# A change to a kernel

A Trainium2 kernel in raw Bass. Each change is traced through the code before it is run; then its result is given, and at the end why.

## The inputs

From the reference program:

~~~python
kernel_name = 'mk_gnn_resnorm_d2_gnn_r8_679d80'
~~~

The reference program's inputs, by name, type and shape:

~~~text
x: float32 [12500, 64]
src: int32 [400000]
dst: int32 [400000]
L0_gnn_W1: float32 [128, 128]
L0_gnn_b1: float32 [128]
L0_gnn_W2: float32 [128, 64]
L0_gnn_b2: float32 [64]
L1_gnn_W1: float32 [64, 64]
L1_gnn_b1: float32 [64]
L1_gnn_W2: float32 [64, 64]
L1_gnn_b2: float32 [64]
~~~

## The kernel

This version passes the check below. Parts that the changes do not touch are left out, as marked.

~~~python
import concourse.bass as bass
from concourse import mybir
from contextlib import ExitStack
P = 128
N_NODES, CH, HID = 12500, 64, 128
N_EDGES = 400000
NBLK = -(-N_NODES // P)
LAST = N_NODES - (NBLK - 1) * P
NC = NBLK * CH
LOGW = 12
W = 1 << LOGW
SORTED = P * W
NODE_BITS = 14
LOW = (1 << NODE_BITS) - 1
REAL = 0x20000000
PAD = 0x30000000
TILES = 16
NCH = -(-N_EDGES // (P * TILES))
NCH += NCH % 2
NT = NCH * TILES
HALF = TILES // 2
GROUPS = TILES // 4
CREDIT = 8
# ... lines 24 to 26 left out
DB = 256
NDB = NBLK * P // DB
# ... lines 29 to 33 left out
SRC_GROUP = 14
PARTS = [9, 9] + [8] * 10
SPLIT = 2048.0
# ... lines 37 to 42 stand in the diff
    ctx = ExitStack()
    with ctx:
        def sb(name, shape, dt):
            return ctx.enter_context(nc.sbuf_tensor(name, shape, dt))
        def sem(name):
            return ctx.enter_context(nc.semaphore(name))
        def dram(name, shape, dt):
            return nc.dram_tensor(name, shape, dt, kind="Internal").ap()
        d_a = dram("table_a", (NBLK * P, HID), f32)
        d_b = dram("table_b", (NBLK * P, HID), f32)
        d_h = dram("table_h", (NBLK * P, CH), f32)
        d_keys = dram("sorted_keys", (SORTED // CH, CH), f32)
        d_sub = dram("sub_heads", (P, CH), f32)
# ... lines 56 to 61 stand in the diff
        X = sb("X", [P, NC], f32)
        NE = N_EDGES // P
        EX = sb("EX", [P, NC], f32)
        HP = sb("HP", [P, NC], f32)
        arena = sb("arena", [P, 2 * W], f32)
        keyb = [arena[:, 0:W], arena[:, W:2 * W]]
        TMP = arena[:, 0:NC]
# ... lines 69 to 80 stand in the diff
        at += BCOLS * P // 2
        one_s = U[:, at:at + 7 * P].bitcast(bf16).rearrange("p (j u n) -> p j u n", j=7, u=2)
        at += 7 * P
        one_d = U[:, at:at + 7 * DB].bitcast(bf16).rearrange("p (j u n) -> p j u n", j=7, u=2)
        assert at + 7 * DB <= 15872
        CT = max(PARTS) * SB * DB // 4
        ct = [U[:, k * CT:(k + 1) * CT].bitcast(mybir.dt.float8e4) for k in range(3)]
# ... lines 88 to 93 stand in the diff
        stage = room[:, 0:PPI * P]
        stageT = room[:, PPI * P:2 * PPI * P]
        sums = room[:, 0:2 * PPI * P]
        R = sb("R", [P, 2, 512], f32)
        S = sb("S", [CH, 2, 512], f32)
        stg = sb("stg", [P, 2, 2 * TILES], i32)
        ident = sb("ident", [P, P], f32)
# ... lines 101 to 104 left out
        w2s = sb("w2s", [HID, CH], f32)
        b1r = sb("b1r", [1, 4 * P], f32)
        ones1 = sb("ones1", [1, P], f32)
        b2b = sb("b2b", [P, CH], f32)
        w_cv = sb("w_cv", [P, 3 * P], f32)
# ... lines 110 to 115 stand in the diff
        qi = sb("qi", [P, NBLK], i32)
        q = qi[:, :].bitcast(f32)
# ... lines 118 to 133 left out
        deg = sb("deg", [P, NBLK], f32)
# ... lines 135 to 138 left out
        iota_i = sb("iota_i", [P, DB], i32)
        iota_r = sb("iota_r", [P, DB], bf16)
        ones_b = sb("ones_b", [P, 1], bf16)
        ones_c = sb("ones_c", [P, 1], f32)
        zrow = sb("zrow", [1, P], bf16)
# ... lines 144 to 149 stand in the diff
        one1 = sb("one1", [1, 1], f32)
        expo = sb("expo", [P, 1], i32)
# ... lines 152 to 155 left out
        ps = ctx.enter_context(nc.psum_tensor("ps", [P, 8, 512], f32))
# ... lines 157 to 164 left out
        keys_out, back_in, masks_out = sem("keys_stored"), sem("heads_loaded"), sem("masks_stored")
        rows1_chosen, rows2_chosen, counts_ready, shifted = (sem(n) for n in (
            "sub_head_rows_chosen", "key_rows_chosen", "counts_ready", "counts_shifted"))
        g_sub, g_key, order_done = sem("sub_heads_gathered"), sem("key_rows_gathered"), sem("order_done")
        gath = [[sem(f"message_rows_gathered_{k}_{h}") for h in range(2)] for k in range(2)]
        gath_cv = [[sem(f"feature_rows_gathered_{k}_{h}") for h in range(2)] for k in range(2)]
        staged_idx = sem("indices_staged")
        t_ready, relu_done, m_ready, scan_done, o_ready, out_copied, out_free = (sem(n) for n in (
            "messages_summed", "relu_done", "columns_ready", "scanned", "rows_turned", "rows_copied", "rows_stored"))
        msk_in = [sem("mask_loaded_0"), sem("mask_loaded_1")]
        outd = [sem("rows_out_0"), sem("rows_out_1")]
        h_staged = sem("conv_nodes_staged")
        g_end, h_ready, h_out = sem("ends_gathered"), sem("features_ready"), sem("features_stored")
        var_ready, deg_ready, rooted = sem("variance_ready"), sem("degree_ready"), sem("rooted")
        shifted_down, exped, sum_ready, logged, out_ready = (sem(n) for n in (
# ... lines 180 to 185 stand in the diff
        cols_made = sem("bucket_numbers_made")
        hot_ready, count_ready, count_copied, count_free = (sem(n) for n in (
            "one_hots_ready", "counts_summed", "counts_copied", "counts_stored"))
        c_out = [sem(f"counts_out_{g}") for g in range(7)]
        deg_summed, degrees_done = sem("degrees_summed"), sem("degrees_done")
        top_ready, top_row, top_one, top_all = (sem(n) for n in (
# ... lines 192 to 196 left out
        passed = {e.engine: sem(f"passed_{n}") for n, e in (("sp", nc.sync), ("pool", nc.gpsimd), ("pe", nc.tensor), ("act", nc.scalar))}
# ... lines 198 to 206 left out
        KEY_BUF = len(plan) % 2
        NTURN = len(turn_from)
        TURNS = [0, NTURN + 1, 2 * NTURN + 1]
# ... lines 210 to 215 stand in the diff
                eng.wait_ge(signal, value)
            eng.sem_inc(passed[eng.engine], 1)
        block = ctx.enter_context(nc.Block())
        @block.sync
        def _(sp):
# ... lines 221 to 246 left out
            def sort_io(k):
# ... lines 248 to 253 left out
                sp.dma_start(headb[:], d_head.rearrange("p o -> (p o)").partition_broadcast(P)).then_inc(back_in, 16)
                if k == 1:
                    later = d_keys.rearrange("a b -> (a b)")[MOST_SAME:MOST_SAME + (P - 1) * W]
                    sp.dma_start(keyb[1 - KEY_BUF][0:P - 1, :], later.rearrange("(p w) -> p w", w=W)).then_inc(back_in, 16)
                else:
                    sp.dma_start(prevk[1:P, :], d_last[0:P - 1, :]).then_inc(back_in, 16)
# ... lines 260 to 282 stand in the diff
                    sp.dma_start(msk[k], cols.partition_broadcast(CH)).then_inc(msk_in[k], 16)
                load(0, 0)
                load(1, 1)
                rows = d_rows.rearrange("(c p k) d -> c p (k d)", p=P, k=TILES)
                with sp.Fori(0, NCH // 2, 1) as i:
                    for k in range(2):
                        c = i * 2 + k
                        g = (chunks_before + c) * GROUPS
                        sp.wait_ge(scan_done, g + (CREDIT + GROUPS))
                        load(c + 2, k)
                        if k == 1:
                            sp.wait_ge(outd[0], (chunks_before + c + 1) * 8)
                            sp.sem_inc(out_free, 1)
                        sp.wait_ge(out_copied, g + (CREDIT + GROUPS))
                        sp.dma_start(rows[bass.ds(c, 1)].rearrange("o p n -> (o p) n"), outr[:, k, :]).then_inc(outd[k], 16)
                    sp.wait_ge(outd[1], (i * 2 + (chunks_before + 2)) * 8)
                    sp.sem_inc(out_free, 1)
                landed = (chunks_before + NCH) * 8 + (chunks_before + NCH) // NCH * 16
                if isinstance(landed, int):
                    sp.wait_ge(msk_in[0], landed)
                    sp.wait_ge(msk_in[1], landed)
# ... lines 304 to 312 stand in the diff
                sort_io(2)
                with sp.Fori(0, 3, 1) as r:
                    sp.wait_ge(h_ready, r + 1)
                    sp.dma_start(d_h.rearrange("(c p) d -> p c d", p=P),
                                 HP[:, :].rearrange("p (c d) -> p c d", d=CH)).then_inc(h_out, 16)
# ... lines 318 to 331 left out
        def _(pool):
# ... lines 333 to 346 left out
            def gather(dst, table, index, signal):
                nc.gpsimd.indirect_dma_start(dst, None, table, bass.IndirectOffsetOnAxis(ap=index, axis=0)).then_inc(signal, 16)
# ... lines 349 to 369 left out
            def pass_gather(chunks_before, lots, width, per):
                with pool.Fori(0, NCH // 2, 1) as i:
                    for k in range(2):
                        c = i * 2 + k
                        used = t_ready if lots == 2 else m_ready
                        pool.wait_ge(used, (chunks_before + c) * GROUPS + (CREDIT - GROUPS))
                        for n in range(lots):
                            lst = (idx_lo[:, bass.ds(c * TILES, TILES)], idx_hi[:, bass.ds(c * TILES, TILES)])[n] \
                                if lots == 2 else idx_lo[:, bass.ds(c * TILES, TILES)]
                            nc.gpsimd.tensor_copy(stg[:, k, n * TILES:(n + 1) * TILES], lst).then_inc(staged_idx, 1)
                        hold(pool, (staged_idx, c * lots + (lots if lots == 2 else per)))
                        for t in range(TILES):
                            for n in range(lots):
                                at = (k * lots + n) * TILES * width + t * width
                                gather(arena[:, at:at + width], ((d_b, d_a)[n] if lots == 2 else d_h),
                                       stg[:, k, n * TILES + t:n * TILES + t + 1],
                                       (gath if lots == 2 else gath_cv)[k][t // HALF])
            def ends(passes):
                stored_rows = passes * NCH + CREDIT
                if isinstance(stored_rows, int):
                    pool.wait_ge(out_free, stored_rows)
                else:
                    hold(pool, (out_free, stored_rows))
# ... lines 393 to 402 stand in the diff
                with pool.Fori(0, 3, 1) as r:
                    hold(pool, (h_out, r * 16 + 16))
                    pass_gather((r + 1) * NCH, 1, CH, r * NCH + (2 * NCH + 1))
                    ends(r + 2)
            with pool.Else():
                pool.wait_ge(flag_ready, 1)
        @block.scalar
        def _(act):
# ... lines 411 to 420 left out
            def odd_banks(k):
                for n in range(NTURN + (k != 1)):
                    for b in range(1, 8, 2):
                        act.wait_ge(turned, 8 * (TURNS[k] + n) + b + 1)
                        if n < NTURN:
                            dst_cols = keyb[1 - turn_from[n]][:, b * 512:(b + 1) * 512]
                            nc.scalar.copy(dst_cols, ps[:, b, :]).then_inc(odd_copied, 1)
                        else:
                            dst_cols = by_tile[:, :, 4 * b:4 * b + 4]
                            nc.scalar.copy(dst_cols, ps[:, b, :].rearrange("p (j q) -> p q j", j=4)).then_inc(odd_copied, 1)
            odd_banks(0)
            odd_banks(1)
            for h in range(2):
# ... lines 434 to 474 stand in the diff
                nc.scalar.activation(dinv[:], e_deg[:], ACT.Sqrt).then_inc(rooted, 1)
                with act.Fori(0, 3, 1) as r:
                    copy_turned(r)
# ... lines 478 to 484 stand in the diff
                with act.Fori(0, 3, 1) as r:
                    copy_turned(r)
                    with act.Fori(0, NDB // SB, 1) as n:
                        act.wait_ge(acc_ready, r * SB + n + 1)
                        nc.scalar.copy(sums, psf[:, 0:SB * DB]).then_inc(acc_copied, 1)
            act.wait_ge(shifted_down, 1)
            nc.scalar.activation(TMP, EX[:], ACT.Exp).then_inc(exped, 1)
# ... lines 492 to 501 left out
        def _(pe):
# ... lines 503 to 519 left out
            def turns(k):
                for n in range(NTURN + (k != 1)):
                    pe.wait_ge(turn_in, TURNS[k] + n + 1)
                    from_buf = keyb[turn_from[n] if n < NTURN else KEY_BUF]
                    for b in range(8):
                        for j in range(4):
                            f = 4 * b + j
                            last = nc.tensor.transpose(ps[:, b, j * P:(j + 1) * P], from_buf[:, f * P:(f + 1) * P], ident[:])
# ... lines 528 to 534 left out
            pe.wait_ge(flag_in, 1)
            nc.tensor.matmul(ps[0:1, 1, 0:1], fl[:, 2:3], ones_c[:], start=True, stop=True).then_inc(flag_in, 1)
            for h in range(2):
                pe.wait_ge(b_shifted, h + 1)
                if h:
                    pe.wait_ge(b_copied, h)
# ... lines 541 to 599 stand in the diff
                    pe.wait_ge(h_staged, r * STEPS + k + 1)
                    for j in range(PPI):
                        last = nc.tensor.transpose(psf[:, j * P:(j + 1) * P], stage[:, j * P:(j + 1) * P], ident[:])
                    last.then_inc(t_turned, 1)
                    pe.wait_ge(t_evac, r * STEPS + k + (STEPS + 1))
                    for j in range(PPI):
# ... lines 606 to 613 stand in the diff
                with pe.Fori(0, 3, 1) as r:
                    project(r)
                    with pe.Fori(0, NCH // 2, 1) as i:
                        for k in range(2):
                            c = i * 2 + k
                            for g in range(GROUPS + 1):
                                if g in (0, GROUPS // 2):
                                    pe.wait_ge(gath_cv[k][g * 2 // GROUPS], (r * (NCH // 2) + i) * (16 * HALF) + 16 * HALF)
                                if g < GROUPS:
                                    G = ((r + 1) * NCH + c) * GROUPS + g
                                    hold(pe, (scan_done, G + (CREDIT - 1)))
                                    for t in range(4):
                                        a = k * TILES * CH + (4 * g + t) * CH
                                        last = nc.tensor.transpose(ps[0:CH, 2 + g % 2, t * P:(t + 1) * P],
# ... lines 628 to 634 stand in the diff
                with pe.Fori(0, 3, 1) as r:
                    project(r)
                    pe.wait_ge(top_ready, r + 1)
                    nc.tensor.transpose(ps[0:1, 4, 0:P], top[:], ident[:]).then_inc(top_row, 1)
                    pe.wait_ge(top_one, r + 1)
                    nc.tensor.matmul(ps[:, 4, 0:1], ones1[:], one1[:], start=True, stop=True).then_inc(top_all, 1)
# ... lines 641 to 664 left out
        def _(dve):
# ... lines 666 to 680 left out
            nc.vector.memset(low_cv[:, 1:2], 0.0)
            dve.wait_ge(made, 9)
# ... lines 683 to 688 stand in the diff
            nc.vector.tensor_scalar(sgn[:, 0:SIGNS - 1], bit[:, 0:SIGNS - 1], -2.0, 1.0, ALU.mult, ALU.add)
            dve.drain()
# ... lines 691 to 693 left out
            for h in range(2):
                hs = slice(h * CH, (h + 1) * CH)
                nc.vector.tensor_copy(w_ab[hs, (2 + h) * P:(3 + h) * P], w1b[hs, :])
                last = nc.vector.tensor_tensor(w_ab[hs, h * P:(h + 1) * P], w_ab[hs, h * P:(h + 1) * P], w1b[hs, :],
# ... lines 698 to 740 left out
            def network(k):
                turn = 0
                for n, (kind, L, d) in enumerate(plan):
# ... lines 744 to 749 left out
                    else:
                        last = network_step(kind, L, d, keyb[n % 2], keyb[(n + 1) % 2])
                        if n + 1 < len(plan) and plan[n + 1][0] == "turn":
                            last.then_inc(turn_in, 1)
                    dve.drain()
                nc.vector.tensor_copy(subh[:], keyb[KEY_BUF].rearrange("p (a b) -> p a b", b=CH)[:, :, 0]).then_inc(heads_ready, 1)
            def segments(k):
                ks, kf = keyb[KEY_BUF], kb_i[1 - KEY_BUF]
                nc.vector.tensor_scalar(kf, kb_i[KEY_BUF], NODE_BITS, None, ALU.logical_shift_right)
                dve.wait_ge(back_in, k * 32 + 32)
                nc.vector.tensor_scalar(prevh[:], prevk[:].bitcast(i32), NODE_BITS, None, ALU.logical_shift_right)
                dve.drain()
# ... lines 762 to 767 stand in the diff
                    nc.vector.tensor_copy(by_tile[:, :, 4 * b:4 * b + 4], ps[:, b, :].rearrange("p (j q) -> p q j", j=4))
                dve.wait_ge(odd_copied, 4 * (TURNS[k] + NTURN + 1))
# ... lines 770 to 772 left out
            def search(k, queries, op):
# ... lines 774 to 777 left out
                rows = HP[:, 0:n * CH].rearrange("p (c d) -> p c d", d=CH)
# ... lines 779 to 805 left out
            def ends(k):
                nc.vector.tensor_scalar(mu[:], cle[:, 1:], -1.0, 0.0, ALU.add, ALU.max)
                dve.drain()
                nc.vector.tensor_copy(e0[:], mu[:])
                dve.drain()
                nc.vector.tensor_scalar(e1[:], e0[:], (SORTED - 1) // (TILES * P) * (TILES * P), None, ALU.bitwise_and)
                nc.vector.tensor_scalar(e2[:], e0[:], P - 1, 4, ALU.bitwise_and, ALU.logical_shift_left)
                nc.vector.tensor_scalar(e3[:], e0[:], 7, TILES - 1, ALU.logical_shift_right, ALU.bitwise_and)
                dve.drain()
                nc.vector.tensor_tensor(e1[:], e1[:], e2[:], ALU.bitwise_or)
                dve.drain()
                nc.vector.tensor_tensor(endr[:], e1[:], e3[:], ALU.bitwise_or)
                dve.wait_ge(shifted, k + 1)
                nc.vector.tensor_tensor(cnt[:], cle[:, 1:], ps[:, 0, 0:NBLK], ALU.subtract)
                dve.drain()
                nc.vector.tensor_scalar(some[:], cnt[:], 0.0, None, ALU.is_gt).then_inc(order_done, 1)
                dve.drain()
# ... lines 823 to 839 left out
            nc.vector.tensor_tensor(mu[:, 0:BCOLS], cle[:, 1:BCOLS + 1], ps[:, 0, 0:BCOLS], ALU.subtract)
            dve.drain()
            nc.vector.tensor_reduce(fl[:, 1:2], mu[:, 0:BCOLS], AX.X, ALU.max)
# ... lines 843 to 849 stand in the diff
            nc.vector.tensor_copy(flag[:], ps[0:1, 1, 0:1]).then_inc(flag_ready, 1)
# ... lines 851 to 854 left out
            nc.vector.tensor_scalar(i2[:, 0:BCOLS], i1[:, 0:BCOLS], 1.0, None, ALU.add).then_inc(starts_ready, 1)
# ... lines 856 to 887 left out
            nc.vector.tensor_scalar(nums, turned_keys, DB - 1, None, ALU.bitwise_and)
            dve.drain()
# ... lines 890 to 921 stand in the diff
                dve.drain()
# ... lines 923 to 930 left out
                nc.vector.tensor_scalar(mu[:], sd[:], 1.0 / CH, EPS, ALU.mult, ALU.add).then_inc(var_ready, 1)
                dve.wait_ge(rooted, n)
                nc.vector.reciprocal(mu[:], sd[:])
# ... lines 934 to 940 stand in the diff
            nc.vector.tensor_tensor(TMP, EX[:], EX[:], ALU.subtract)
            nc.vector.memset(HP[:], 0.0)
# ... lines 943 to 970 left out
            def out_of(r, t, tv, n, inv):
                nc.vector.tensor_tensor(tv, tv, inv, ALU.mult)
                dve.drain()
                nc.vector.tensor_tensor(tv, tv, b_cv[:, bass.ds(r * CH, CH)][:, None, :].to_broadcast([P, n, CH]), ALU.add)
# ... lines 975 to 982 stand in the diff
                network(2)
# ... lines 984 to 1064 left out
~~~

## The check

Each version is built for the chip and then run in the instruction-level simulator with its race detector on. The run must end, and the outputs must be finite and agree with the reference within bounds. A version can fail by a data race, a semaphore race, a deadlock, NaN or inf, wrong values, a read of memory that it has not written, or a refusal by the build. The simulator fills memory that was never written with NaN and refuses most reads of bytes that still belong to an earlier tile.

## Change 1, to the kernel above

~~~diff
--- before.py
+++ after.py
@@ -37,6 +37,7 @@
 PAIRS = NBLK // 2
 PPI = 7
 SIGNS = 8
+WINDOW_END = NBLK * P - P
 def gnn(nc, x, src, dst, w1, b1, w2, b2, cw1, cb1, cw2, cb2, out):
     f32, bf16, i32, f16 = mybir.dt.float32, mybir.dt.bfloat16, mybir.dt.int32, mybir.dt.float16
     ALU, ACT, AX = mybir.AluOpType, mybir.ActivationFunctionType, mybir.AxisListType
@@ -56,6 +57,8 @@
         d_head = dram("heads", (P, 1), f32)
         d_last = dram("last_keys", (P, 1), f32)
         d_keep = dram("keep", (1, SORTED), bf16)
+        d_local = dram("local_sources", (1, SORTED), bf16)
+        d_first = dram("window_firsts", (P, 2), i32)
         d_pen = dram("penalty", (1, SORTED), bf16)
         d_rows = dram("scan_rows", (NT * P, CH), f32)
         d_count = dram("edge_counts", (NDB, P, NBLK * DB // 2), bf16)
@@ -69,12 +72,15 @@
         U = sb("U", [P, 15872], f32)
         idx_lo = U[:, 0:NT].bitcast(i32)
         idx_hi = U[:, NT:2 * NT].bitcast(i32)
+        loc = [U[:, NT + k * TILES * P // 2:NT + (k + 1) * TILES * P // 2].bitcast(bf16) for k in range(2)]
+        one_a = [U[:, NT + TILES * P + k * 512:NT + TILES * P + (k + 1) * 512] for k in range(2)]
         at = 2 * NT
         msk_all = U[:, at:at + TILES * P].bitcast(bf16)
         msk = [msk_all[0:CH, k * TILES * P:(k + 1) * TILES * P] for k in range(2)]
         at += TILES * P
         keep = U[:, at:at + W // 2].bitcast(bf16)
         pen = U[:, at + W // 2:at + W].bitcast(bf16)
+        local = U[:, at + W:at + W + W // 2].bitcast(bf16)
         vS = U[:, at:at + BCOLS * P // 2].bitcast(bf16)
         at += BCOLS * P // 2
         vD = U[:, at:at + BCOLS * P // 2].bitcast(bf16)
@@ -88,6 +94,8 @@
         ct_load = [U[:, k * CT:(k + 1) * CT].bitcast(bf16) for k in range(3)]
         ctile = arena[:, 0:7 * SRC_GROUP * DB // 4].bitcast(mybir.dt.float8e4).rearrange("p (g n) -> p g n", g=7)
         ctile_out = arena[:, 0:7 * SRC_GROUP * DB // 4].bitcast(bf16).rearrange("p (g n) -> p g n", g=7)
+        rows_b = HP[:, 0:2 * TILES * HID].rearrange("p (k t d) -> p k t d", k=2, t=TILES)
+        window = [HP[:, (2 * TILES + k) * HID:(2 * TILES + k + 1) * HID] for k in range(2)]
         parts = arena[:, 0:NC].bitcast(f16).rearrange("p (c n) -> p c n", n=P)
         room = sb("room", [P, 2 * TILES * CH], f32)
         outr = room[:, :].rearrange("p (k n) -> p k n", k=2)
@@ -110,6 +118,7 @@
         b_cv = sb("b_cv", [P, 3 * CH], f32)
         low_cv = sb("low_cv", [P, 3], f32)
         pcol = sb("pcol", [P, 1], i32)
+        pcolf = sb("pcolf", [P, 1], f32)
         bit = sb("bit", [P, SIGNS], i32)
         sgn = sb("sgn", [P, SIGNS], f32)
         flip = sb("flip", [P, SIGNS], f32)
@@ -144,6 +153,9 @@
         orow = sb("orow", [1, 512], bf16)
         join = sb("join", [P, CH], f32)
         fl = sb("fl", [P, 4], f32)
+        win = sb("win", [P, 2], i32)
+        win_top = sb("win_top", [P, 2], i32)
+        firsts = iota_i[0:1, :]
         flag = sb("flag", [1, 1], i32)
         top = sb("top", [P, 1], f32)
         row1 = sb("row1", [1, P], f32)
@@ -180,6 +192,8 @@
             "logits_shifted", "exponentiated", "sum_ready", "logarithm_done", "output_ready"))
         stored = sem("output_stored")
         ex_free = sem("ex_free")
+        firsts_in, one_a_ready = sem("window_firsts_loaded"), sem("one_hot_sources_ready")
+        win_in = [sem("window_loaded_0"), sem("window_loaded_1")]
         flag_in, flag_ready = sem("overflows_found"), sem("path_chosen")
         starts_ready, g_pairs, b_shifted, b_turned, b_copied, b_ready = (sem(n) for n in (
             "bucket_rows_chosen", "bucket_rows_gathered", "buckets_aligned", "buckets_turned", "buckets_copied", "bucket_columns_ready"))
@@ -210,6 +224,12 @@
         QCOLS = [NBLK, BCOLS, NBLK]
         QUERIED = [0, NBLK, NBLK + BCOLS]
         STEPS = PAIRS // PPI
+        FUSED = NCH // NDB
+        PHASES = GROUPS + 2
+        BPAIRS = NBLK // 2
+        def share(c, g):
+            f = c * PHASES + g
+            return range(f * BPAIRS // (FUSED * PHASES), (f + 1) * BPAIRS // (FUSED * PHASES))
         by_tile = keyb[1 - KEY_BUF].rearrange("p (q f) -> p q f", q=P)
         def hold(eng, *waits):
             for signal, value in waits:
@@ -260,23 +280,16 @@
                     sp.wait_ge(masks_ready, k // 2 + 1)
                     rows, t = (d_pen, pen) if k == 0 else (d_keep, keep)
                     sp.dma_start(rows.rearrange("o (p w) -> (o p) w", p=P), t).then_inc(masks_out, 16)
-                    sp.wait_ge(masks_out, k // 2 * 16 + 16)
+                    if k == 0:
+                        sp.dma_start(d_local.rearrange("o (p w) -> (o p) w", p=P), local).then_inc(masks_out, 16)
+                        sp.dma_start(d_first, win[:]).then_inc(masks_out, 16)
+                    sp.wait_ge(masks_out, 48 + k // 2 * 16)
+                    if k == 0:
+                        sp.dma_start(firsts, d_first.rearrange("(o p) k -> o (p k)", o=1)).then_inc(firsts_in, 16)
             sort_io(0)
             sp.wait_ge(order_done, 1)
             load_edges()
             sort_io(1)
-            sp.sem_inc(count_free, CREDIT)
-            with sp.Fori(0, NDB, 1) as d:
-                for g in range(7):
-                    hold(sp, (count_copied, d * 49 + (g * 7 + 7 + CREDIT)))
-                    half = SRC_GROUP * DB // 2
-                    sp.dma_start(d_count[bass.ds(d, 1), :, g * half:(g + 1) * half].rearrange("o p n -> (o p) n"),
-                                 ctile_out[:, g, :]).then_inc(c_out[g], 16)
-                    if g:
-                        sp.wait_ge(c_out[g - 1], d * 16 + 16)
-                        sp.sem_inc(count_free, 1)
-                sp.wait_ge(c_out[6], d * 16 + 16)
-                sp.sem_inc(count_free, 1)
             def pass_io(mask_row, chunks_before):
                 def load(c, k):
                     cols = mask_row[bass.ds(c * (TILES * P), TILES * P)]
@@ -304,9 +317,52 @@
                 else:
                     hold(sp, (msk_in[0], landed), (msk_in[1], landed))
             sp.sem_inc(out_free, CREDIT)
-            pass_io(d_pen[0, :], 0)
+            sp.sem_inc(count_free, CREDIT)
+            sp.wait_ge(firsts_in, 16)
             sp.wait_ge(flag_ready, 1)
+            sp.wait_ge(order_done, 2)
             general = sp.value_load(flag[0:1, 0:1])
+            with sp.If(general > 0):
+                pass_io(d_pen[0, :], 0)
+            with sp.Else():
+                rows = d_rows.rearrange("(c p k) d -> c p (k d)", p=P, k=TILES)
+                def load(c, k):
+                    edges = bass.ds(c * (TILES * P), TILES * P)
+                    first = sp.value_load(firsts[:, bass.ds(c, 1)], min_val=0, max_val=WINDOW_END)
+                    sp.dma_start(msk[k], d_pen[0, edges].partition_broadcast(CH)).then_inc(msk_in[k], 16)
+                    sp.dma_start(loc[k], d_local[0, edges].partition_broadcast(P)).then_inc(win_in[k], 16)
+                    sp.dma_start(window[k], d_a[bass.ds(first, P), :]).then_inc(win_in[k], 16)
+                load(0, 0)
+                load(1, 1)
+                with sp.Fori(0, NDB, 1) as d:
+                    stored_lots = 0
+                    for n in range(FUSED):
+                        c, k = d * FUSED + n, n % 2
+                        g = c * GROUPS
+                        sp.wait_ge(t_ready, g + (CREDIT + GROUPS))
+                        sp.wait_ge(scan_done, g + (CREDIT + GROUPS))
+                        load(c + 2, k)
+                        if n:
+                            sp.wait_ge(outd[1 - k], d * (FUSED * 8) + (n + 1) // 2 * 16)
+                            sp.sem_inc(out_free, 1)
+                        hold(sp, (out_copied, g + (CREDIT + GROUPS)))
+                        sp.dma_start(rows[bass.ds(c, 1)].rearrange("o p n -> (o p) n"), outr[:, k, :]).then_inc(outd[k], 16)
+                        for lot in range(stored_lots, share(n, PHASES - 1).stop // 7):
+                            hold(sp, (count_copied, d * BPAIRS + (lot * 7 + 7 + CREDIT)))
+                            half = SRC_GROUP * DB // 2
+                            sp.dma_start(d_count[bass.ds(d, 1), :, lot * half:(lot + 1) * half].rearrange("o p n -> (o p) n"),
+                                         ctile_out[:, lot, :]).then_inc(c_out[lot], 16)
+                            if lot:
+                                sp.wait_ge(c_out[lot - 1], d * 16 + 16)
+                                sp.sem_inc(count_free, 1)
+                            stored_lots = lot + 1
+                    sp.wait_ge(outd[1], d * (FUSED * 8) + FUSED * 8)
+                    sp.sem_inc(out_free, 1)
+                    sp.wait_ge(c_out[6], d * 16 + 16)
+                    sp.sem_inc(count_free, 1)
+                for k in range(2):
+                    sp.wait_ge(msk_in[k], NCH * 8 + 16)
+                    sp.wait_ge(win_in[k], NCH * 16 + 32)
             with sp.If(general > 0):
                 sp.wait_ge(ex_free, 1)
                 load_edges()
@@ -393,10 +449,20 @@
                 for c in range(NBLK):
                     gather(EX[:, c * CH:(c + 1) * CH], d_rows, endr[:, c:c + 1], g_end)
             pool.wait_ge(order_done, 2)
-            pass_gather(0, 2, HID, 0)
-            ends(1)
             pool.wait_ge(flag_ready, 1)
             general = pool.value_load(flag[0:1, 0:1])
+            with pool.If(general > 0):
+                pass_gather(0, 2, HID, 0)
+            with pool.Else():
+                with pool.Fori(0, NDB, 1) as d:
+                    for n in range(FUSED):
+                        c, k = d * FUSED + n, n % 2
+                        pool.wait_ge(t_ready, c * GROUPS + (CREDIT - GROUPS))
+                        nc.gpsimd.tensor_copy(stg[:, k, 0:TILES], idx_lo[:, bass.ds(c * TILES, TILES)]).then_inc(staged_idx, 1)
+                        hold(pool, (staged_idx, c + 1))
+                        for t in range(TILES):
+                            gather(rows_b[:, k, t, :], d_b, stg[:, k, t:t + 1], gath[k][t // HALF])
+            ends(1)
             with pool.If(general > 0):
                 search_rows(2)
                 pool.wait_ge(order_done, 3)
@@ -434,41 +500,52 @@
                 act.wait_ge(b_turned, h + 1)
                 half = BCOLS // 2 * P
                 nc.scalar.copy(arena[:, h * half:(h + 1) * half], psf[:, 0:half]).then_inc(b_copied, 1)
-            act.wait_ge(b_ready, 1)
-            act.sem_inc(count_copied, CREDIT)
-            with act.Fori(0, NDB, 1) as d:
-                for g in range(7):
-                    act.wait_ge(count_free, d * 7 + (g + 1 + CREDIT - 7))
-                    for j in range(7):
-                        hold(act, (count_ready, d * 49 + (g * 7 + j + 1 + CREDIT)))
-                        nc.scalar.copy(ctile[:, g, j * 512:(j + 1) * 512], ps[:, j, :], saturate=False).then_inc(count_copied, 1)
-            def copy_rows(c, k, g, before):
+            def copy_rows(c, k, g, before, bank):
                 G = (before + c) * GROUPS + g
                 act.wait_ge(o_ready, G + (CREDIT + 1))
                 if g == 0:
                     act.wait_ge(out_free, before + c + (CREDIT - 1))
-                nc.scalar.copy(outr[:, k, g * 4 * CH:(g + 1) * 4 * CH], ps[:, 4 + g % 2, 0:4 * CH]).then_inc(out_copied, 1)
+                nc.scalar.copy(outr[:, k, g * 4 * CH:(g + 1) * 4 * CH], ps[:, bank, 0:4 * CH]).then_inc(out_copied, 1)
             act.sem_inc(relu_done, CREDIT)
             act.sem_inc(out_copied, CREDIT)
-            with act.Fori(0, NCH // 2, 1) as i:
-                for k in range(2):
-                    c = i * 2 + k
-                    for g in range(GROUPS + 2):
-                        if g < GROUPS:
-                            G = c * GROUPS + g
-                            act.wait_ge(t_ready, G + (CREDIT + 1))
-                            act.wait_ge(m_ready, G + (CREDIT - 1))
-                            nc.scalar.activation(R[:, g % 2, :], ps[:, g % 2, :], ACT.Relu).then_inc(relu_done, 1)
-                        if g >= 2:
-                            copy_rows(c, k, g - 2, 0)
+            act.sem_inc(count_copied, CREDIT)
+            def relu(c, g):
+                G = c * GROUPS + g
+                act.wait_ge(t_ready, G + (CREDIT + 1))
+                act.wait_ge(m_ready, G + (CREDIT - 1))
+                nc.scalar.activation(R[:, g % 2, :], ps[:, g % 2, :], ACT.Relu).then_inc(relu_done, 1)
+            act.wait_ge(b_ready, 1)
+            act.wait_ge(flag_ready, 1)
+            general = act.value_load(flag[0:1, 0:1])
+            with act.If(general > 0):
+                with act.Fori(0, NCH // 2, 1) as i:
+                    for k in range(2):
+                        for g in range(PHASES):
+                            if g < GROUPS:
+                                relu(i * 2 + k, g)
+                            if g >= 2:
+                                copy_rows(i * 2 + k, k, g - 2, 0, 4 + g % 2)
+            with act.Else():
+                with act.Fori(0, NDB, 1) as d:
+                    for n in range(FUSED):
+                        c, k = d * FUSED + n, n % 2
+                        for g in range(PHASES):
+                            if g < GROUPS:
+                                relu(c, g)
+                            if g >= 2:
+                                copy_rows(c, k, g - 2, 0, 4)
+                            for m in share(n, g):
+                                if m % 7 == 0:
+                                    act.wait_ge(count_free, d * 7 + (m // 7 + 1 + CREDIT - 7))
+                                hold(act, (count_ready, d * BPAIRS + (m + 1 + CREDIT)))
+                                nc.scalar.copy(ctile[:, m // 7, m % 7 * 512:(m % 7 + 1) * 512], ps[:, 5 + m % 2, :],
+                                               saturate=False).then_inc(count_copied, 1)
             act.wait_ge(var_ready, 1)
             nc.scalar.activation(sd[:], mu[:], ACT.Sqrt).then_inc(rooted, 1)
             def copy_turned(r):
                 with act.Fori(0, STEPS, 1) as k:
                     act.wait_ge(t_turned, r * STEPS + k + (STEPS + 1))
                     nc.scalar.copy(stageT[:], psf[:, 0:PPI * P]).then_inc(t_evac, 1)
-            act.wait_ge(flag_ready, 1)
-            general = act.value_load(flag[0:1, 0:1])
             with act.If(general > 0):
                 odd_banks(2)
                 act.wait_ge(deg_ready, 1)
@@ -478,7 +555,7 @@
                     with act.Fori(0, NCH // 2, 1) as i:
                         for k in range(2):
                             for g in range(GROUPS):
-                                copy_rows(i * 2 + k, k, g, (r + 1) * NCH)
+                                copy_rows(i * 2 + k, k, g, (r + 1) * NCH, 4 + g % 2)
             with act.Else():
                 act.wait_ge(deg_ready, 1)
                 nc.scalar.activation(dinv[:], e_deg[:], ACT.Sqrt).then_inc(rooted, 1)
@@ -541,59 +618,79 @@
                 for c in range(BCOLS // 2):
                     last = nc.tensor.transpose(psf[:, c * P:(c + 1) * P], HP[:, c * 2 * P:c * 2 * P + P], ident[:])
                 last.then_inc(b_turned, 1)
-            pe.wait_ge(b_ready, 1)
-            nc.tensor.matmul(ps[:, 7, 0:NBLK], zrow[:], orow[:, 0:NBLK], start=True, stop=False)
+            pe.wait_ge(order_done, 2)
             pe.sem_inc(count_ready, CREDIT)
-            with pe.Fori(0, NDB, 1) as d:
-                for g in range(7):
-                    for j in range(7):
-                        m = g * 7 + j
-                        pe.wait_ge(hot_ready, d * 49 + (m + 1))
-                        hold(pe, (count_copied, d * 49 + (m + 1 + CREDIT - 7)))
-                        for u in range(2):
-                            for half in range(2):
-                                nc.tensor.matmul(ps[:, 7, bass.ds(d * 2 + half, 1)], one_d[:, j, u, half * P:(half + 1) * P],
-                                                 ones_b[:], start=False, stop=False)
-                            last = nc.tensor.matmul(ps[:, j, u * DB:(u + 1) * DB], one_s[:, j, u, :], one_d[:, j, u, :],
-                                                    start=True, stop=True)
-                        last.then_inc(count_ready, 1)
-            nc.tensor.matmul(ps[:, 7, 0:NBLK], zrow[:], orow[:, 0:NBLK], start=False, stop=True).then_inc(deg_summed, 1)
-            pe.wait_ge(order_done, 2)
             pe.sem_inc(t_ready, CREDIT)
             pe.sem_inc(m_ready, CREDIT)
             pe.sem_inc(o_ready, CREDIT)
-            def sum_messages(c, k, g):
+            def second_product(c, g):
                 G = c * GROUPS + g
-                pe.wait_ge(relu_done, G + (CREDIT - 1))
+                pe.wait_ge(relu_done, G + (CREDIT + 1))
+                pe.wait_ge(scan_done, G + (CREDIT - 1))
+                nc.tensor.matmul(ps[0:CH, 2 + g % 2, :], w2s[:], R[:, g % 2, :], start=True, stop=True).then_inc(m_ready, 1)
+            def rows_back(c, g, before, bank, banks):
+                G = (before + c) * GROUPS + g
+                hold(pe, (scan_done, G + (CREDIT + 1)), (out_copied, G + (CREDIT + 1 - banks)))
                 for t in range(4):
-                    o = ps[:, g % 2, t * P:(t + 1) * P]
-                    for n in range(2):
-                        a = (k * 2 + n) * TILES * HID + (4 * g + t) * HID
-                        last = nc.tensor.matmul(o, arena[:, a:a + HID], ident[:], start=n == 0, stop=n == 1)
-                last.then_inc(t_ready, 1)
-            def rows_back(c, g, before):
-                G = (before + c) * GROUPS + g
-                hold(pe, (scan_done, G + (CREDIT + 1)), (out_copied, G + (CREDIT - 1)))
-                for t in range(4):
-                    last = nc.tensor.transpose(ps[:, 4 + g % 2, t * CH:(t + 1) * CH], S[:, g % 2, t * P:(t + 1) * P],
+                    last = nc.tensor.transpose(ps[:, bank, t * CH:(t + 1) * CH], S[:, g % 2, t * P:(t + 1) * P],
                                                ident[0:CH, 0:CH])
                 last.then_inc(o_ready, 1)
-            with pe.Fori(0, NCH // 2, 1) as i:
-                for k in range(2):
-                    c = i * 2 + k
-                    for g in range(GROUPS + 2):
-                        if g in (0, GROUPS // 2):
-                            pe.wait_ge(gath[k][g * 2 // GROUPS], i * (32 * HALF) + 32 * HALF)
-                        if g < GROUPS:
-                            sum_messages(c, k, g)
-                        if 0 <= g - 1 < GROUPS:
-                            G = c * GROUPS + g - 1
-                            pe.wait_ge(relu_done, G + (CREDIT + 1))
-                            pe.wait_ge(scan_done, G + (CREDIT - 1))
-                            nc.tensor.matmul(ps[0:CH, 2 + (g - 1) % 2, :], w2s[:], R[:, (g - 1) % 2, :],
-                                             start=True, stop=True).then_inc(m_ready, 1)
-                        if g >= 2:
-                            rows_back(c, g - 2, 0)
+            pe.wait_ge(flag_ready, 1)
+            general = pe.value_load(flag[0:1, 0:1])
+            with pe.If(general > 0):
+                with pe.Fori(0, NCH // 2, 1) as i:
+                    for k in range(2):
+                        c = i * 2 + k
+                        for g in range(PHASES):
+                            if g in (0, GROUPS // 2):
+                                pe.wait_ge(gath[k][g * 2 // GROUPS], i * (32 * HALF) + 32 * HALF)
+                            if g < GROUPS:
+                                pe.wait_ge(relu_done, c * GROUPS + (g + CREDIT - 1))
+                                for t in range(4):
+                                    o = ps[:, g % 2, t * P:(t + 1) * P]
+                                    for n in range(2):
+                                        a = (k * 2 + n) * TILES * HID + (4 * g + t) * HID
+                                        last = nc.tensor.matmul(o, arena[:, a:a + HID], ident[:], start=n == 0, stop=n == 1)
+                                last.then_inc(t_ready, 1)
+                            if 0 <= g - 1 < GROUPS:
+                                second_product(c, g - 1)
+                            if g >= 2:
+                                rows_back(c, g - 2, 0, 4 + g % 2, 2)
+            with pe.Else():
+                nc.tensor.matmul(ps[:, 7, 0:NBLK], zrow[:], orow[:, 0:NBLK], start=True, stop=False)
+                with pe.Fori(0, NDB, 1) as d:
+                    for n in range(FUSED):
+                        c, k = d * FUSED + n, n % 2
+                        for g in range(PHASES):
+                            if g < GROUPS:
+                                G = c * GROUPS + g
+                                pe.wait_ge(relu_done, G + (CREDIT - 1))
+                                if g == 0:
+                                    pe.wait_ge(win_in[k], d * (FUSED * 16) + (n // 2 + 1) * 32)
+                                hold(pe, (one_a_ready, G + 1))
+                                nc.tensor.matmul(ps[:, g % 2, :], window[k], one_a[g % 2], start=True, stop=False)
+                                if g in (0, GROUPS // 2):
+                                    hold(pe, (gath[k][g * 2 // GROUPS], d * (FUSED * 8 * HALF) + (n // 2 + 1) * 16 * HALF))
+                                for t in range(4):
+                                    last = nc.tensor.matmul(ps[:, g % 2, t * P:(t + 1) * P], rows_b[:, k, 4 * g + t, :],
+                                                            ident[:], start=False, stop=t == 3)
+                                last.then_inc(t_ready, 1)
+                            if 0 <= g - 1 < GROUPS:
+                                second_product(c, g - 1)
+                            if g >= 2:
+                                rows_back(c, g - 2, 0, 4, 1)
+                            for m in share(n, g):
+                                pe.wait_ge(hot_ready, d * BPAIRS + (m + 1))
+                                hold(pe, (count_copied, d * BPAIRS + (CREDIT + max(m - 1, 0))))
+                                for u in range(2):
+                                    for half in range(2):
+                                        nc.tensor.matmul(ps[:, 7, bass.ds(d * 2 + half, 1)],
+                                                         one_d[:, m % 7, u, half * P:(half + 1) * P],
+                                                         ones_b[:], start=False, stop=False)
+                                    last = nc.tensor.matmul(ps[:, 5 + m % 2, u * DB:(u + 1) * DB], one_s[:, m % 7, u, :],
+                                                            one_d[:, m % 7, u, :], start=True, stop=True)
+                                last.then_inc(count_ready, 1)
+                nc.tensor.matmul(ps[:, 7, 0:NBLK], zrow[:], orow[:, 0:NBLK], start=False, stop=True).then_inc(deg_summed, 1)
             pe.wait_ge(ld_cw, 144)
             def project(r):
                 with pe.Fori(0, STEPS, 1) as k:
@@ -606,8 +703,6 @@
                         last = nc.tensor.matmul(psf[:, 1024 + j * P:1024 + (j + 1) * P], stageT[:, j * P:(j + 1) * P],
                                                 w_cv[:, bass.ds(r * P, P)], start=True, stop=True)
                     last.then_inc(t_proj, 1)
-            pe.wait_ge(flag_ready, 1)
-            general = pe.value_load(flag[0:1, 0:1])
             with pe.If(general > 0):
                 turns(2)
                 pe.wait_ge(order_done, 3)
@@ -628,7 +723,7 @@
                                                                    arena[:, a:a + CH], ident[:])
                                     last.then_inc(m_ready, 1)
                                 if g >= 1:
-                                    rows_back(c, g - 1, (r + 1) * NCH)
+                                    rows_back(c, g - 1, (r + 1) * NCH, 4 + (g - 1) % 2, 2)
             with pe.Else():
                 pe.sem_inc(ct_used, CREDIT)
                 BANKS = [(b * 512, min(512, SB * DB - b * 512)) for b in range(-(-SB * DB // 512))]
@@ -683,6 +778,7 @@
             nc.vector.tensor_scalar(qi[:], qi[:], NODE_BITS, REAL | LOW, ALU.logical_shift_left, ALU.bitwise_or)
             nc.vector.tensor_scalar(qbi[:], qbi[:], 15, REAL, ALU.logical_shift_left, ALU.bitwise_or)
             nc.vector.tensor_copy(iota_r[:], iota_i[:])
+            nc.vector.tensor_copy(pcolf[:], pcol[:])
             for j in range(SIGNS - 1):
                 nc.vector.tensor_scalar(bit[:, j:j + 1], pcol[:], j, 1, ALU.logical_shift_right, ALU.bitwise_and)
             dve.drain()
@@ -762,6 +858,23 @@
                 nc.vector.tensor_tensor(keep[:, 1:W], kf[:, 1:W], kf[:, 0:W - 1], ALU.is_equal)
                 nc.vector.tensor_tensor(keep[:, 0:1], kf[:, 0:1], prevh[:], ALU.is_equal).then_inc(turn_in, 1)
                 dve.drain()
+                if k == 0:
+                    hi = EX[:, 0:W].bitcast(i32)
+                    half = W // 2
+                    assert half == TILES * P
+                    nc.vector.tensor_scalar(hi, kf, LOW, None, ALU.bitwise_and)
+                    dve.drain()
+                    hi2 = hi.rearrange("p (c n) -> p c n", n=half)
+                    nc.vector.tensor_scalar(win[:], hi2[:, :, 0], WINDOW_END, None, ALU.min)
+                    nc.vector.tensor_reduce(win_top[:], hi2, AX.X, ALU.max)
+                    dve.drain()
+                    nc.vector.tensor_tensor(local.rearrange("p (c n) -> p c n", n=half), hi2,
+                                            win[:, :, None].to_broadcast([P, 2, half]), ALU.subtract)
+                    nc.vector.tensor_tensor(win_top[:], win_top[:], win[:], ALU.subtract)
+                    dve.drain()
+                    nc.vector.tensor_reduce(fl[:, 3:4], win_top[:], AX.X, ALU.max)
+                    dve.drain()
+                    nc.vector.tensor_scalar(fl[:, 3:4], fl[:, 3:4], float(P - 1), None, ALU.is_gt)
                 nc.vector.tensor_scalar(pen[:, :], keep[:, :], 2 * BIG, -BIG, ALU.mult, ALU.add).then_inc(masks_ready, 1)
                 for b in range(0, 8, 2):
                     dve.wait_ge(turned, 8 * (TURNS[k] + NTURN) + b + 1)
@@ -843,7 +956,7 @@
             dve.drain()
             nc.vector.tensor_scalar(fl[:, 1:2], fl[:, 1:2], float(MOST), None, ALU.is_gt)
             dve.drain()
-            nc.vector.tensor_tensor(fl[:, 2:3], fl[:, 0:1], fl[:, 1:2], ALU.add).then_inc(flag_in, 1)
+            nc.vector.tensor_reduce(fl[:, 2:3], fl[:, :], AX.X, ALU.max).then_inc(flag_in, 1)
             nc.vector.tensor_copy(e0[:, 0:BCOLS], cle[:, 1:BCOLS + 1])
             dve.drain()
             dve.wait_ge(flag_in, 2)
@@ -890,32 +1003,20 @@
             nc.vector.scalar_tensor_tensor(HP[:, 0:NBC], nums, 1.0, EX[:, 0:NBC], ALU.add, ALU.mult)
             dve.drain()
             nc.vector.tensor_scalar(vD, HP[:, 0:NBC], -1.0, None, ALU.add).then_inc(b_ready, 1)
-            dve.drain()
-            with dve.Fori(0, NDB, 1) as d:
-                for m in range(49):
-                    dve.wait_ge(count_ready, d * 49 + (m + 1 + CREDIT - 7))
-                    for u in range(2):
-                        b = d * NBLK + (2 * m + u)
-                        nc.vector.tensor_scalar(one_s[:, m % 7, u, :], iota_r[:, 0:P], vS[:, bass.ds(b, 1)], None, ALU.is_equal)
-                        last = nc.vector.tensor_scalar(one_d[:, m % 7, u, :], iota_r[:], vD[:, bass.ds(b, 1)], None, ALU.is_equal)
-                    last.then_inc(hot_ready, 1)
-            dve.wait_ge(deg_summed, 1)
-            nc.vector.tensor_copy(deg[:], ps[:, 7, 0:NBLK])
-            dve.wait_ge(count_copied, NDB * 49 + CREDIT)
-            dve.wait_ge(count_free, NDB * 7 + CREDIT)
             dve.drain().then_inc(order_done, 1)
+            def scan(G, k, g, op0, op1):
+                dve.wait_ge(m_ready, G + (CREDIT + 1))
+                dve.wait_ge(o_ready, G + (CREDIT - 1))
+                dve.wait_ge(scan_done, G + CREDIT)
+                nc.vector.tensor_tensor_scan(S[:, g % 2, :], msk[k][:, g * 512:(g + 1) * 512],
+                                             ps[0:CH, 2 + g % 2, :], S[:, 1 - g % 2, 511:512],
+                                             op0, op1).then_inc(scan_done, 1)
             def scans(before, op0, op1):
                 with dve.Fori(0, NCH // 2, 1) as i:
                     for k in range(2):
                         dve.wait_ge(msk_in[k], (i * 2 + before + 2) * 8 + before // NCH * 16)
                         for g in range(GROUPS):
-                            G = (i * 2 + before + k) * GROUPS + g
-                            dve.wait_ge(m_ready, G + (CREDIT + 1))
-                            dve.wait_ge(o_ready, G + (CREDIT - 1))
-                            dve.wait_ge(scan_done, G + CREDIT)
-                            nc.vector.tensor_tensor_scan(S[:, g % 2, :], msk[k][:, g * 512:(g + 1) * 512],
-                                                         ps[0:CH, 2 + g % 2, :], S[:, 1 - g % 2, 511:512],
-                                                         op0, op1).then_inc(scan_done, 1)
+                            scan((i * 2 + before + k) * GROUPS + g, k, g, op0, op1)
             def layer_norm(t, n):
                 tv = nodes(t)
                 nc.vector.tensor_reduce(mu[:], tv, AX.X, ALU.add)
@@ -934,7 +1035,35 @@
                 dve.drain()
                 return nc.vector.tensor_tensor(tv, tv, bc_in(mu), ALU.mult)
             dve.sem_inc(scan_done, CREDIT)
-            scans(0, ALU.min, ALU.max)
+            dve.wait_ge(flag_ready, 1)
+            general = dve.value_load(flag[0:1, 0:1])
+            with dve.If(general > 0):
+                scans(0, ALU.min, ALU.max)
+            with dve.Else():
+                with dve.Fori(0, NDB, 1) as d:
+                    for n in range(FUSED):
+                        c, k = d * FUSED + n, n % 2
+                        dve.wait_ge(msk_in[k], d * (FUSED * 8) + (n // 2 + 1) * 16)
+                        dve.wait_ge(win_in[k], d * (FUSED * 16) + (n // 2 + 1) * 32)
+                        for g in range(PHASES):
+                            if g < GROUPS:
+                                dve.wait_ge(t_ready, c * GROUPS + (g + CREDIT - 1))
+                                nc.vector.tensor_scalar(one_a[g % 2], loc[k][:, g * 512:(g + 1) * 512], pcolf[:], None,
+                                                        ALU.is_equal).then_inc(one_a_ready, 1)
+                            for m in share(n, g):
+                                dve.wait_ge(count_ready, d * BPAIRS + (m + 1 + CREDIT - 7))
+                                for u in range(2):
+                                    b = d * NBLK + (2 * m + u)
+                                    nc.vector.tensor_scalar(one_s[:, m % 7, u, :], iota_r[:, 0:P], vS[:, bass.ds(b, 1)],
+                                                            None, ALU.is_equal)
+                                    last = nc.vector.tensor_scalar(one_d[:, m % 7, u, :], iota_r[:], vD[:, bass.ds(b, 1)],
+                                                                   None, ALU.is_equal)
+                                last.then_inc(hot_ready, 1)
+                            if 0 <= g - 1 < GROUPS:
+                                scan(c * GROUPS + (g - 1), k, g - 1, ALU.min, ALU.max)
+                dve.wait_ge(deg_summed, 1)
+                nc.vector.tensor_copy(deg[:], ps[:, 7, 0:NBLK])
+                dve.wait_ge(count_free, NDB * 7 + CREDIT)
             dve.wait_ge(g_end, 16 * NBLK)
             nc.vector.tensor_tensor(nodes(EX), nodes(EX), bc_out(b2b), ALU.add)
             dve.drain()
@@ -975,8 +1104,6 @@
                 dve.drain()
                 nc.vector.tensor_scalar(t, t, low_cv[:, bass.ds(r, 1)], None, ALU.max)
                 dve.drain()
-            dve.wait_ge(flag_ready, 1)
-            general = dve.value_load(flag[0:1, 0:1])
             with dve.If(general > 0):
                 dve.drain().then_inc(ex_free, 1)
                 pair_keys(2, e_dst, e_src)
~~~

### Trace

1. Hunks in order.
- WINDOW_END = 98*128-128 = 12416.
- DRAM `d_local`, `d_first`.
- U views `loc`, `one_a`, `local`; HP views `rows_b`, `window`; SBUF `pcolf`, `win`, `win_top`; `firsts` over `iota_i`.
- Semaphores `firsts_in`, `one_a_ready`, `win_in`.
- FUSED = 196//49 = 4, PHASES = 6, BPAIRS = 49, `share`.
- SP: mask stores, fused loop. Pool: gathers of `d_b` only. ACT: relu, row copies, count copies. PE: window product, counts in banks 5 and 6, rows in bank 4, degrees in bank 7. DVE: window numbers, `fl` reduce, one-hots, fused scans.

2. U addresses, in fp32 columns. `idx_lo` 0..3136, `loc` 3136..5184, `one_a` 5184..6208, `msk` 6272..8320, `keep` 8320..10368, `pen` 10368..12416, `local` 12416..14464. vS needs 49*98 = 4802 columns, so BCOLS is at least 38. With 38, vS is 8320..10752, vD ..13184, one_s ..14080, one_d ..15872, exactly the assert. `loc` and `one_a` cover only `idx_hi`, which the Else side never reads. `local` overlaps vD and the one-hots. Is its store finished before they are written? SP waits `masks_out` 48 (pen, local, first: 3*16) before `load_edges()`, whose data the second sort needs, and vD follows that sort. Ordered. For k=2 the wait is 64 after a fourth store, which also agrees.

3. HP: `rows_b` is 2*16*128 = 4096 columns and `window` 4096..4352, inside 6272. The last earlier HP use is the vD computation, followed by `dve.drain().then_inc(order_done, 1)`; SP and Pool both wait `order_done` 2. The later `memset(HP)` follows `deg_summed`, which PE raises after its last read.

4. Window numbers. Half a row is 2048 keys, one chunk, so entry 2p+k of `d_first` is chunk c. Load reaches c = 197 of 256. PAD>>14 is 0xC000, masked to 0, so chunk 195's pads give a large negative local and match no partition. bf16 rounding cannot bring such a value into 0..127, and values 0..127 are exact. A last chunk starting near 12480 clamps to 12416 and tops out at 83. About 64 nodes fill a chunk, so the limit of 127 should hold. `firsts` overwrites `iota_i` after `iota_r` was copied; the chain goes through `masks_ready`.

5. Does `hi = EX[:, 0:W]` in segments(0) hit live data? The table-building lines are left out, so EX's state there is not visible. Likewise, the wait ordering the `d_a` stores before SP's window reads is not printed; Pool already gathered from `d_a`, and its chain through the search gathers to DVE's `order_done` is plausible.

6. `tensor_reduce(fl[:, 2:3], fl[:, :], ...)` reads column 2, its own output. Who wrote it first? Columns 1 and 3 have printed writers; column 0 was read by the removed add, with its writer left out; column 2 has no printed earlier writer. An initial memset would sit among omitted lines. If there is none, this is an unwritten read. It stays unresolved and is the weakest printed line.

7. Loads. Per k there are 98+1 loads: `msk_in` 99*16 = 1584 = 196*8+16; `win_in` 99*32 = 3168 = 196*16+32. In the loop, n=0 d=0 waits 16 and 32; n=3 d=48 waits 48*32+32 and 48*64+64. The two DMAs on one `win_in` could mix only if a later load were in flight. `load(c + 2, k)` follows t_ready and scan_done of all four groups of c, so window, loc and msk readers are done and each wait is for a full count.

8. Gathers. Pool waits t_ready 4c+4, meaning chunk c-2 complete. Eight gathers give 128 per half; PE waits d*256+(n//2+1)*128. For d=0, n=2 that is 256, the second k=0 chunk. `staged_idx` is c+1, one copy per chunk.

9. Message bank. The window matmul [128 nodes x 128] by [128 x 512] has start=True on the whole 2 KiB bank and sets bits on 512 columns. Four 128-column matmuls with start=False then add. Only t=3 carries stop; the Trainium skill says last_mm behaves as 0x0, so the other columns hold full sums. Relu waits `t_ready` from the last of them. Column t*128+p matches gathered tile 4g+t, the flat order that the mask already uses.

10. Count bank reuse: pair m uses bank 5+m%2. At m=2 PE needs pair 0 copied: wait 49d+9, right. At m=0 of the next d, bank 5 was last used by m=48; the wait 49d+8 covers all 49. one_s slot m%7: DVE waits count m-6 above credit, pair m-7 done; 49 is a multiple of 7, so the wrap holds. Banks 0/1, 2/3, 4, 5/6 and 7 are disjoint, so no two engines meet in one bank unguarded: bank 4 has one buffer and `banks`=1 gives out_copied G+8, all earlier copies.

11. Stores. share ends at 12, 24, 36, 49, so lots completed after n=0..3 are 1, 3, 5, 7. `count_free` gains 6 plus a final 1 per d. ACT's wait for lot 0 of d is 7d+2, matching the previous d's lot 0. `out_free` gains 3+1 per d: 196+8, what ends(1) asks for. The outd waits at n=1,2,3 are 16,16,32 on semaphores 0,1,0.

12. Can the engines wait in a ring? At phase g DVE makes one_a g (needs t_ready of G-2), hot pairs (need m-7), then scan g-1 (needs PE's product g-1, after message g). PE phase g: message g, product g-1 (needs relu g-1), rows g-2 (needs scan g-2 from DVE phase g-1), counts (hot made before DVE's scan g-1). ACT phase g: relu g, row copy g-2, then counts, which release PE's m+2. Each edge points back or to an earlier item of the same phase. ACT at chunk 4d+1 needs chunk 4d-1 free; SP gives that after c_out[6], whose copies ACT made in chunk 4d-1. No ring.

13. Removed waits: DVE's `count_copied` wait is implied by `count_free`, since each store follows its copies. ctile in arena no longer meets gathered rows, which live in HP. PE's b_ready wait is replaced by order_done 2, raised later. Reuse of U after the loop: SP has seen all count copies, scans and message sums.

14. Operands: int bitwise_and, min, max and subtract stay below 2^24; the `one_a` is_equal has an fp32 scalar; DVE reads one PSUM tensor in the scan. `pcolf`, `win` and `win_top` add 20 bytes.

15. Weighing: every printed semaphore, bank and address closes. The riskiest new access is `fl[:, :]` with column 2, which no printed line closes; next is EX in segments(0). Without a visible failing line, the forecast is that the version should pass, with an unwritten read of `fl` as the main alternative.

Verdict before the run: it passes the check (chance of passing: 66 in 100).

### Result

The version failed with a data race.

~~~text
RaceCondition: Single-core race (core 0)
WRITE(arena) without proper synchronization with prior op READ(arena) which is DVE instruction #623, but this WRITE is only synchronized with DVE instructions through #622.
Prior Instruction I-9148 : DVE TensorScalarPtr out=[dt.int32@EX_set:[[6272, 128], [1, 4096]]] in=[dt.int32@arena_set+4096:[[8192, 128], [1, 4096]], 16383] op0=AluOpType.bitwise_and reverse0=False op1=AluOpType.bypass reverse1=False apply_transpose=False is_tensor_scalar_addr=False is_scalar_tensor_tensor=False is_tensor_tensor_scan=False negate_second_output=False 
Current Instruction I-3829 : ACT TensorCopy wait:S[keys_turned]>=114 out=[dt.float32@arena_set+4100:[[8192, 128], [32, 128], [1, 4]]] in=[dt.float32@ps_set+512:[[4096, 128], [1, 128], [128, 4]]]  update:S[odd_banks_copied]++1
~~~

## Trying a fix

The message names two accesses to arena column 4096 onward, which is `keyb[1 - KEY_BUF]`. DVE #623 reads `kf` with mask 16383 into `EX`. ACT writes the same buffer at 4100, bank 1 of `by_tile`, after `keys_turned` 114 = 8*14 + 2. PE may turn as soon as `turn_in` rises, and that increment sits on the `keep[:, 0:1]` line, DVE #622, which before change 1 was the last read of `kf` ahead of the copies into `by_tile`. The added line `tensor_scalar(hi, kf, LOW, ...)` reads `kf` after that signal, so ACT may overwrite it first. The repair puts this read ahead of the increment. Moving only the read before the `keep[:, 0:1]` line does so with the counts unchanged; later added lines read only `EX`, `win`, `win_top` and `fl`.

~~~diff
--- before.py
+++ after.py
@@ -857,12 +857,12 @@
                 dve.drain()
                 nc.vector.tensor_tensor(keep[:, 1:W], kf[:, 1:W], kf[:, 0:W - 1], ALU.is_equal)
-                nc.vector.tensor_tensor(keep[:, 0:1], kf[:, 0:1], prevh[:], ALU.is_equal).then_inc(turn_in, 1)
-                dve.drain()
                 if k == 0:
                     hi = EX[:, 0:W].bitcast(i32)
+                    nc.vector.tensor_scalar(hi, kf, LOW, None, ALU.bitwise_and)
+                nc.vector.tensor_tensor(keep[:, 0:1], kf[:, 0:1], prevh[:], ALU.is_equal).then_inc(turn_in, 1)
+                dve.drain()
+                if k == 0:
                     half = W // 2
                     assert half == TILES * P
-                    nc.vector.tensor_scalar(hi, kf, LOW, None, ALU.bitwise_and)
-                    dve.drain()
                     hi2 = hi.rearrange("p (c n) -> p c n", n=half)
                     nc.vector.tensor_scalar(win[:], hi2[:, :, 0], WINDOW_END, None, ALU.min)
~~~

The increment of `turn_in` now follows the `hi` read of `kf`, as it already follows the `keep[:, 1:W]` read, so ACT's copy is ordered behind it. The drain that stays after `keep[:, 0:1]` also orders `hi` before its readers, and no count or space changes. The race stopped the run early, so an unwritten column 2 in the reduce over `fl`, or a fault of the fused loop, may still show. Passing is somewhat more likely than not. Chance of passing: 66 in 100.

The patched version passed the check.

The run confirms that the race is gone and that the reduce over `fl` passes in the simulator. Nothing printed says which side of `general > 0` the run took, so it shows the fused loop to be sound only if that side ran. The patched version was not run on a chip. The patch cures the fault: `turn_in` now covers the read of `kf`. It gives up the overlap of that one read with PE's turns in `segments(0)`. The read could equally stand before the `keep[:, 1:W]` line.

## Why change 1 failed

The deciding rule is in the message and the code: an increment covers only work up to its own instruction. The `dve.drain()` that follows it here carries no increment, so it signals nobody. Before the change, the increment sat on the last read of `kf` ahead of the copies into `by_tile`, which protected the buffer.

The Trainium skill says engines run in parallel and meet only through semaphores, so ACT could also overwrite keys during the read on a chip and give wrong window numbers. That was not run.

The trace in hindsight. Step 5 visited `hi = EX[:, 0:W]` but asked only whether the destination `EX` was live. It never asked how long the source `kf` stays valid. Step 15 then claimed that "every printed semaphore, bank and address closes", though `turn_in` in `segments` had not been traced at all.

The printed lines were enough: `kf = kb_i[1 - KEY_BUF]`, `.then_inc(turn_in, 1)` directly above the new block, `by_tile = keyb[1 - KEY_BUF].rearrange(...)`, and ACT's copy into `by_tile` after only a wait on `turned`. DVE's own even-bank copies stay behind the new read and the `dve.drain()` that follows it. ACT's odd-bank copies do not.

Step 6 called `fl[:, :]` with column 2 the weakest line, and step 15 made it the main alternative. The patched version keeps that line unchanged and passes the check, so the simulator saw no unwritten read there. The counts in steps 7, 8, 10 and 11 hold on recount. Step 12 has one order wrong: SP raises `out_free` for chunk 4d-1 after its wait on `outd[1]` and before its wait on `c_out[6]`. That release does not need `c_out[6]`, so the slip does not create a ring.

To carry over. When a change adds a read after an instruction that increments a semaphore, follow that semaphore to every engine it releases, directly or through another engine. Check whether any of them overwrites the new read's source, perhaps under another name for the same buffer, with no other wait that orders the write after the read.
